# A change to a kernel

A Trainium2 kernel in raw Bass. Each change is traced through the code before it is run; then its result is given, and at the end why.

## The inputs

From the reference program:

~~~python
kernel_name = 'mk_hybrid_d1_jaxref_r8_64d692'
~~~

The reference program's inputs, by name, type and shape:

~~~text
L0_attn_a_x: float32 [16, 256, 128]
L0_attn_a_wq: float32 [128, 128]
L0_attn_a_bq: float32 [128]
L0_attn_a_wk: float32 [128, 128]
L0_attn_a_bk: float32 [128]
L0_attn_a_wv: float32 [128, 128]
L0_attn_a_bv: float32 [128]
L0_attn_a_wo: float32 [128, 128]
L0_attn_a_bo: float32 [128]
L0_attn_b_W_qkv: float32 [128, 384]
L0_attn_b_b_qkv: float32 [384]
L0_attn_b_W_proj: float32 [128, 128]
L0_attn_b_b_proj: float32 [128]
L0_ffn_Wr: float32 [128, 8]
L0_ffn_Wg: float32 [8, 128, 512]
L0_ffn_Wu: float32 [8, 128, 512]
L0_ffn_Wd: float32 [8, 512, 128]
~~~

## The kernel

This version passes the check below. Parts that the changes do not touch are left out, as marked.

~~~python
import math
import struct
from contextlib import ExitStack
import concourse.bass as bass
from concourse import mybir
F32 = mybir.dt.float32
BF16 = mybir.dt.bfloat16
I32 = mybir.dt.int32
ALU = mybir.AluOpType
ACT = mybir.ActivationFunctionType
AX_X = mybir.AxisListType.X
P = 128
B, T, D = 16, 256, 128
H, HD = 16, 8
NBLK = B * T // P
TERMS = 6
ROWS = TERMS * HD
E, HID = 8, 512
HB = HID // P
G = 2
HALF = NBLK // 2
SIZE = (16, 16)
BASE = (0, SIZE[0])
QUADS = (SIZE[0] // 4, SIZE[1] // 4)
TILES = 2 * NBLK + E - 1
OWN = 2 * SIZE[0] + E - 1
EARLY = 2 * SIZE[0] - E + 1
MIXED = OWN - EARLY
CST_DESC, CST_TILE, CST_HEAD, CST_TRIU = 0, E, E + TILES, E + TILES + P
# ... lines 30 to 35 left out
POS = [8 * (h // 8) + 4 * (h % 2) + (h % 8) // 2 for h in range(H)]
RING = 3
RSQRT_MAGIC = float(0x5F3759DF)
def blocks(n):
    return NBLK * (n // G) + BASE[n % G]
def quads(n):
    return blocks(n) // 4
def after(eng, sem, value):
    if isinstance(value, int) and value <= 0:
        return
    eng.wait_ge(sem, value)
class Layer:
    pass
def build(nc, A, out):
    with ExitStack() as ctx:
# ... lines 51 to 63 left out
        x = sb("x", [P, NBLK, D])
        cst = sb("cst", [P, CST_COLS])
        mean_rstd = sb("mean_rstd", [P, NBLK, 2])
        bn6 = sb("bn6", [P, NBLK, 6])
        nwt = sb("nwt", [P, 3, NBLK])
# ... lines 69 to 71 left out
        ones_row = sb("ones_row", [1, T])
# ... lines 73 to 79 left out
        vp = [sb(f"vp{r}", [P, 2, H, 32]) for r in range(RING)]
# ... lines 81 to 85 left out
        rden = sb("rden", [P, H])
# ... lines 87 to 90 left out
        junk = sb("junk", [P, 3, T])
        st = sb("st", [P, 4])
        row = sb("row", [1, 56])
        prow = sb("prow", [1, 8, H])
        half = sb("half", [1, 2, H])
        scb = [sb(f"scb{r}", [P, 2, H]) for r in range(RING)]
        neg_shift = [sb(f"neg_shift{r}", [8, 2]) for r in range(RING)]
        wg = sb("wg", [P, E * HID])
        wu = sb("wu", [P, E * HID])
        wd = sb("wd", [P, E * HID])
        wr = sb("wr", [P, E])
        xn = sb("xn", [P, NBLK, D])
        pT_rows = pT[:].rearrange("p a (b c) -> p (a b) c", c=D)
        def gathered(g, pair):
            return pT_rows[:, pair, :] if g == 0 else xn[:, pair, :]
# ... lines 106 to 109 left out
        lg = sb("lg", [P, SIZE[0], E])
        ea = sb("ea", [P, SIZE[0], E])
        eb = sb("eb", [P, SIZE[0], E])
        pick = [sb(f"pick{i}", [P, SIZE[0], E]) for i in range(2)]
        pickb = sb("pickb", [P, SIZE[0], E], BF16)
        counts = sb("counts", [P, 2, SIZE[0], E])
        v12 = sb("v12", [P, 3, SIZE[0]])
        e1 = sb("e1", [P, SIZE[0]])
        slotf = sb("slotf", [P, 2, SIZE[0]])
        slot = [sb(f"slot{g}", [P, 2, SIZE[g]], I32) for g in range(G)]
        wgt = [sb(f"wgt{g}", [P, 2, SIZE[g]]) for g in range(G)]
# ... lines 121 to 127 left out
        cmpt = sb("cmpt", [1, max(OWN, TILES - EARLY), E])
        tef = sb("tef", [1, TILES])
        tem = sb("tem", [1, TILES])
        te = sb("te", [1, TILES], I32)
        xin = [sb(f"xin{i}", [P, D]) for i in range(2)]
        xTt = [sb(f"xTt{i}", [P, P]) for i in range(2)]
        sg = [sb(f"sg{i}", [P, HID]) for i in range(2)]
        wgc = [sb(f"wgc{i}", [P, HID]) for i in range(2)]
        wuc = [sb(f"wuc{i}", [P, HID]) for i in range(2)]
        hT = [sb(f"hT{i}", [P, HB, P]) for i in range(2)]
        ysb = [sb(f"ysb{i}", [P, D]) for i in range(2)]
        xg = dram("xg", (TILES * P, D))
        eo = dram("eo", (TILES * P, D))
# ... lines 141 to 150 left out
        s_chain = sem("s_chain")
# ... lines 152 to 160 left out
        r_sem = {n: sem("R_" + n) for n in ["xn", "T_ps", "T", "lg_ps", "lg", "d12", "e12", "pickb", "cnt_ps", "cnt",
                                            "slots", "x"]}
        r_scat = [sem(f"R_scat{g}") for g in range(G)]
        r_gat = [sem(f"R_gat{q}") for q in range(NBLK // 4)]
        f_sem = {n: sem("F_" + n) for n in ["T_ps", "xT", "wg", "wu", "g", "u", "silu", "h", "y_ps", "y"]}
# ... lines 166 to 172 left out
        SEMS = ["w", "w_vo", "wp", "bcol_ps", "bcol", "xs", "xT_ps", "xT", "qk_ps", "qk", "split", "scr_w", "stack",
                "S", "mx", "mxu", "mT", "m1", "m2", "mscr", "mrow", "ST", "exp", "pT", "PV", "oT", "tO_ps",
                "rden", "on", "onT_ps", "onT", "y", "x1", "v_ps", "v",
# ... lines 176 to 189 left out
        LA = layer("A", True)
        LB = layer("B", False)
        LB.s["pT"] = LB.s["exp"]
        def kcols(L):
            return 384 if L.causal else 512
        def pe_setup(pe, L):
# ... lines 196 to 198 left out
            for o in range(2):
                last = nc.tensor.matmul(psM[:, o:o + 1], L.b_perm[0:1, o, :], ones_row[0:1, 0:1],
# ... lines 201 to 236 left out
        def pe_step(pe, L, j, c, P_, V_, S_, T_, O_):
# ... lines 238 to 259 left out
            def out_transposes(qb):
                for q in range(4):
                    last = nc.tensor.transpose(psN[:, q * P:(q + 1) * P], oT[:, q, qb * P:(qb + 1) * P], ident[:])
                last.then_inc(s["tO_ps"], 1)
# ... lines 264 to 274 left out
            for h in range(H):
# ... lines 276 to 291 left out
                if S_:
                    if h == 0:
                        after(pe, s["stack"], 64 * (bS + 1))
                    after(pe, s["mx"], 16 * bS + h - 1)
                    last_s = scores(0)
                if T_:
                    if h % 8 == 0:
                        after(pe, s["mrow"], 32 * (2 * bT + h // 8 + 1))
                    after(pe, s["exp"], 16 * bT + h - 1)
# ... lines 301 to 314 left out
                if h == 1:
                    if T_:
                        after(pe, s["mxu"] if L.causal else s["mx"], (2 if L.causal else 16) * (bT + 1))
                        after(pe, s["x1"], 2 * bO)
# ... lines 319 to 321 left out
                if h == 1 and S_ and not L.causal:
                    after(pe, s["pool"], PCH * (j - 1))
                    after(pe, s["v"], bS)
                    after(pe, s["row"], 4 * j if P_ else 4 * min(j, B))
                    nc.tensor.matmul(psM[:, 0:2 * H], ones_row[0:1, 0:P],
                                     prow[0:1, 0:2, :].rearrange("p a h -> p (a h)"),
                                     start=True, stop=True, skip_group_check=True)
                    for u in range(2):
                        last = nc.tensor.matmul(psM[0:8, 2 * H + u:2 * H + u + 1],
                                                prow[0:1, 2, 8 * u:8 * u + 8], ones_row[0:1, 0:1],
# ... lines 332 to 337 left out
                if h == 12 and V_:
# ... lines 339 to 343 left out
                    else:
                        after(pe, s["qk"], 2 * B)
# ... lines 346 to 354 left out
                if h == 4 and O_:
# ... lines 356 to 358 left out
                    else:
                        after(pe, s["x1"], 2 * bO)
# ... lines 361 to 365 left out
                if h == 9 and S_:
                    after(pe, s["mxu"] if L.causal else s["mx"], 2 * bS + 1 if L.causal else 16 * bS + 8)
                    after(pe, s["qk"], 2 * (j + 1) if P_ else 2 * B)
# ... lines 369 to 372 left out
                if h == 11 and O_:
                    after(pe, s["x1"], 2 * bO + 1)
# ... lines 375 to 381 left out
        def act_setup(act, L):
            act.wait_ge(L.s["bcol_ps"], 1)
            nc.scalar.activation(L.b_col[:], psM[:, 0:2], ACT.Copy).then_inc(L.s["bcol"], 1)
            act.wait_ge(L.s["bcol"], 1)
        def act_xT(act, L, j):
            after(act, L.s["xT_ps"], j + 1)
            after(act, L.s["v_ps"], j - 2)
            nc.scalar.activation(xT[j % 3][:], psM[:, 0:T], ACT.Copy).then_inc(L.s["xT"], 1)
# ... lines 390 to 401 left out
        def act_sum(act, L, j, i):
# ... lines 403 to 408 left out
            nc.scalar.activation(junk[:, i - 1, :], src, ACT.Square if i == 1 else ACT.Abs,
                                 accum_out=st[:, i:i + 1]).then_inc(s["col"], 1)
        def act_step(act, L, j, c, P_, V_, S_, T_, O_):
# ... lines 412 to 415 left out
            def split_copy(i):
# ... lines 417 to 420 left out
                nc.scalar.activation(part[:, :, i, :], src[:], ACT.Copy).then_inc(s["split"], 1)
            def high_max(b, u, ring):
                after(act, s["mT"], 2 * b + u + 1)
                after(act, s["mscr"], 16 * (2 * b + u))
                if L.causal:
                    nc.scalar.activation(mrow[0:8, 0, :], (psM, psN)[u][0:8, 0:T], ACT.Copy).then_inc(s["m1"], 1)
# ... lines 427 to 430 left out
            def evac_oT(b, half):
                after(act, s["PV"], 4 * b + 2 * half + 2)
                after(act, s["tO_ps"], 2 * b)
                nc.scalar.activation(oT[:, 2 * half:2 * half + 2, :], psO[half][:].rearrange("p (a t) -> p a t", a=2),
                                     ACT.Copy).then_inc(s["oT"], 1)
            def evac_onT(qb):
                after(act, s["onT_ps"], 2 * bO + qb + 1)
                after(act, s["y"], 2 * bO + qb)
                nc.scalar.activation(onT[:], psN[:, 0:P], ACT.Copy).then_inc(s["onT"], 1)
            for h in range(H):
# ... lines 441 to 456 left out
                if T_:
# ... lines 458 to 460 left out
                    if L.causal:
                        nc.scalar.activation(pT[:, g % 8, 0:cols], psT[g % 2][:, 0:cols], ACT.Exp,
                                             scale=float(HD) ** -0.5).then_inc(s["exp"], 1)
                    else:
                        i = POS[g]
                        r = (c - 3) % 3
                        nc.scalar.activation(pT[:, g % 8, 0:cols], psT[g % 2][:, 0:cols], ACT.Exp,
                                             scale=scb[r][:, 0, i:i + 1],
                                             bias=scb[r][:, 1, i:i + 1]).then_inc(s["exp"], 1)
# ... lines 470 to 485 left out
        def dve_xs(dve, L, j):
            after(dve, L.s["xT_ps"], j)
            for k in range(2):
                blk = 2 * j + k
                ins = nc.vector.tensor_scalar(xs[:, k, :].unsqueeze(1), x[:, bass.ds(blk, 1), :],
                                              mean_rstd[:, bass.ds(blk, 1), 0:1].rearrange("p a b -> p (a b)"),
                                              mean_rstd[:, bass.ds(blk, 1), 1:2].rearrange("p a b -> p (a b)"),
# ... lines 493 to 519 left out
        def dve_step(dve, L, j, c, P_, V_, S_, T_, O_):
# ... lines 521 to 523 left out
            C_ = not L.causal and 0 <= j - 1 < B
# ... lines 525 to 536 left out
            def normalise(qb):
                after(dve, s["tO_ps"], 2 * bO + qb + 1)
# ... lines 539 to 542 left out
                nc.vector.tensor_tensor(out=on[:].rearrange("p (h c) -> p h c", c=HD), in0=o4[:, :, 0:HD],
                                        in1=rden[:].unsqueeze(2).to_broadcast([P, H, HD]),
                                        op=ALU.mult).then_inc(s["on"], 1)
            def residual(qb):
                after(dve, s["y"], 2 * bO + qb + 1)
                after(dve, s["xb"], bO + 1)
                blk = x[:, bass.ds(2 * bO + qb, 1), :]
                nc.vector.tensor_tensor(out=blk, in0=blk, in1=psN[:, P:2 * P].unsqueeze(1),
                                        op=ALU.add).then_inc(s["x1"], 1)
            for h in range(H):
                if L.causal and ((h == 8 and S_) or (h == 0 and T_)):
                    b, u = (bS, 0) if h == 8 else (bT, 1)
                    after(dve, s["mx"], 16 * b + 8 * u + 8)
# ... lines 556 to 558 left out
                if S_:
# ... lines 560 to 568 left out
                    nc.vector.tensor_reduce(mx3[:, u, 0:n, pos:pos + 1].rearrange("p a b -> p (a b)"),
                                            psS[h % 2][:, 0:kcols(L)].rearrange("p (a k) -> p a k", a=n),
                                            AX_X, ALU.max).then_inc(s["mx"], 1)
# ... lines 572 to 581 left out
                if h == 1 and S_ and not L.causal:
                    r = (c - 2) % 3
                    after(dve, s["bc_ps"], j - 1)
                    after(dve, s["exp"], 16 * (j - 5) + 16)
                    nc.vector.tensor_copy(scb[r][:].rearrange("p a h -> p (a h)"),
                                          psM[:, 0:2 * H]).then_inc(s["bc"], 1)
                    nc.vector.tensor_copy(neg_shift[r][:], psM[0:8, 2 * H:2 * H + 2]).then_inc(s["bc"], 1)
# ... lines 589 to 617 left out
        def pool_chain(pool, L, b):
# ... lines 619 to 621 left out
            inf_x = row[0:1, 48:49].to_broadcast([1, H])
# ... lines 623 to 651 left out
        def pool_step(pool, L, j, c, P_, V_, S_, T_, O_):
# ... lines 653 to 666 left out
            if not L.causal and 0 <= j - 1 < B:
# ... lines 668 to 672 left out
            if not L.causal:
                L.pool_hook(pool, j, H)
            if L.causal and T_:
                for h in range(H):
                    after(pool, s["exp"], 16 * bT + h + 1)
# ... lines 678 to 708 left out
        def sp_step(sp, L, j, c, P_, V_, S_, T_, O_):
# ... lines 710 to 722 left out
            stack = 0 <= j - 1 < B
# ... lines 724 to 737 left out
        def pipeline(step, eng, L, first=0):
            def flags(j):
                return [0 <= j < B] + [0 <= j - d < B for d in (2, 2, 3, 4)]
            for j in range(first, B + 4):
# ... lines 742 to 764 left out
        def tiles_done(p, l, count):
            return 16 * (l * ((TILES + 1 - p) // 2) + (count + 1 - p) // 2)
        def ffn_over(eng, l):
            eng.wait_ge(f_sem["y"], TILES * (l + 1))
            for i in range(2):
                eng.wait_ge(f_st[i], tiles_done(i, l, TILES))
        def layer_over(eng, L):
            s = L.s
            for name, count in (("x1", 2 * B), ("y", 2 * B), ("exp", 16 * B), ("PV", 4 * B), ("oT", 2 * B),
                                ("onT", 2 * B), ("stack", 64 * B), ("mrow", 64 * B), ("v", B), ("split", 4 * B),
                                ("pT", 16 * B)):
                eng.wait_ge(s[name], count)
# ... lines 777 to 781 left out
        AHEAD = TILES - 10
# ... lines 783 to 788 left out
        ROUTE_LN, ROUTE_T, ROUTE_LG, ROUTE_PICK, ROUTE_CNT, ROUTE_SUM, ROUTE_BASE, ROUTE_SLOT = 0, 1, 2, 3, 4, 5, 6, 7
        POOL_COPIES = ROUTE_SLOT + 2
# ... lines 791 to 804 left out
        def dve_tokens(dve, n, lo, hi):
            for k in range(lo, hi):
                nc.vector.tensor_scalar(xn[:, k, :], x[:, k, :], mean_rstd[:, k, 0:1], mean_rstd[:, k, 1:2],
                                        ALU.subtract, ALU.mult).then_inc(r_sem["xn"], 1)
        def pe_tokens(pe, n, i):
            g, r = n % G, r_sem
# ... lines 811 to 817 left out
        def pe_logits(pe, n, i):
            r = r_sem
# ... lines 820 to 825 left out
        def pe_counts(pe, n):
            r, w = r_sem, SIZE[n % G] * E
# ... lines 828 to 832 left out
        def pe_route(pe, l, k):
            n, free = 2 * l + 1, l * TILES + k + 1
            if k in (ROUTE_T, ROUTE_LG, ROUTE_CNT):
                pe.wait_ge(f_sem["xT"], free)
            if k == ROUTE_T:
                pe_tokens(pe, n, QUADS[1] - 1)
            if k == ROUTE_LG:
                pe_logits(pe, n, QUADS[1] - 1)
            if k == ROUTE_CNT:
                pe_counts(pe, n)
            for b in range(2 if l == 0 else 0):
                if k in (AHEAD_XT[b], AHEAD_QK[b], AHEAD_QSUM[b], AHEAD_ROWS[b]):
                    pe.wait_ge(f_sem["xT"], min(free, (l + 1) * TILES))
                if k == AHEAD_XT[b]:
                    pe_xT(pe, LB, b)
                if k == AHEAD_QK[b]:
                    pe_qk(pe, LB, b)
                if k == AHEAD_QSUM[b]:
                    pe_qsum(pe, LB, b)
                if k == AHEAD_ROWS[b]:
                    pe_rows(pe, LB, b)
        def act_tokens(act, n, i):
            r = r_sem
            act.wait_ge(r["T_ps"], quads(n) + i + 1)
            after(act, r["lg_ps"], quads(n) + max(i - 3, 0))
            nc.scalar.activation(xnT[i % 4][:], psM[:], ACT.Copy).then_inc(r["T"], 1)
        def act_weights(act, n):
            r = r_sem
            act.wait_ge(r["d12"], n + 1)
            size = SIZE[n % G]
            nc.scalar.activation(e1[:, 0:size], v12[:, 2, 0:size], ACT.Exp).then_inc(r["e12"], 1)
# ... lines 864 to 871 stand in the diff
                if k == AHEAD_QK[b]:
                    act_sum(act, LB, b, 3)
                    act_qk(act, LB, b, 0)
                    act_qk(act, LB, b, 1)
                if k == AHEAD_ABS[b]:
                    act_abs(act, LB, b)
                    act_sum(act, LB, b, 1)
                if k == AHEAD_QSUM[b]:
                    act_sum(act, LB, b, 2)
        def dve_counts(dve, n):
            r = r_sem
            dve.wait_ge(r["cnt_ps"], n + 1)
            size = SIZE[n % G]
            nc.vector.tensor_copy(counts[:, :, 0:size, :],
                                  psM[:, 0:2 * size * E].rearrange("p (a k e) -> p a k e", a=2, e=E)).then_inc(r["cnt"], 1)
            dve.wait_ge(r["cnt"], n + 1)
        def dve_logits(dve, n, lo, hi, count):
            r = r_sem
            dve.wait_ge(r["lg_ps"], quads(n) + hi)
            c0, c1 = 4 * E * lo, 4 * E * hi
            nc.vector.tensor_copy(lg[:].rearrange("p k e -> p (k e)")[:, c0:c1],
                                  logit_bank(n, hi - 1)[:, c0:c1]).then_inc(r["lg"], 1)
            dve.wait_ge(r["lg"], count)
        def dve_route(dve, l, k):
# ... lines 896 to 901 stand in the diff
            if k == ROUTE_LG:
                dve_logits(dve, n, QUADS[1] - 1, QUADS[1], LG_COPIES[n] + 2)
            if k == ROUTE_PICK:
                dve_pick(dve, n, 0, late, SIZE[1])
                dve_pick(dve, n, 1, late, SIZE[1])
# ... lines 907 to 913 stand in the diff
                dve_route_part(dve, n, 4)
                dve_route_part(dve, n, 5)
            if k == ROUTE_SLOT:
                dve_route_part(dve, n, 6)
            if k == ROUTE_SLOT + 1:
                dve_route_part(dve, n, 7)
            if k == ROUTE_SLOT + 2:
                dve_route_part(dve, n, 8)
            for b in range(2 if l == 0 else 0):
                if k == AHEAD_QSUM[b]:
                    dve_qmax(dve, LB, b)
                if k == AHEAD_ROWS[b]:
                    dve_rows(dve, LB, b)
            if l == 0 and k == AHEAD_ROWS[0] + 2:
                dve_seed(dve, LB, 0)
        def dve_pick(dve, n, i, lo, hi):
            shape = [P, hi - lo, E]
            desc = cst[:, CST_DESC:CST_DESC + E].unsqueeze(1).to_broadcast(shape)
            lgs, ea_, pick_ = (t[:, lo:hi, :] for t in (lg, ea, pick[i]))
            v, last = v12[:, i, lo:hi], slotf[:, 0, lo:hi]
            link(nc.vector.tensor_reduce(v, lgs, AX_X, ALU.max))
            link(nc.vector.tensor_tensor(out=ea_, in0=lgs, in1=v.unsqueeze(2).to_broadcast(shape), op=ALU.is_equal))
            link(nc.vector.tensor_tensor(out=ea_, in0=ea_, in1=desc, op=ALU.mult))
            link(nc.vector.tensor_reduce(last, ea_, AX_X, ALU.max))
# ... lines 938 to 942 left out
        def dve_picked(dve, n):
            size = SIZE[n % G]
            nc.vector.tensor_tensor(out=pickb[:, 0:size, :], in0=pick[0][:, 0:size, :], in1=pick[1][:, 0:size, :],
                                    op=ALU.add).then_inc(r_sem["pickb"], 1)
            nc.vector.tensor_tensor(out=v12[:, 2, 0:size], in0=v12[:, 1, 0:size], in1=v12[:, 0, 0:size],
                                    op=ALU.subtract).then_inc(r_sem["d12"], 1)
        def dve_route_part(dve, n, stage):
            g = n % G
            r = r_sem
            size = SIZE[g]
# ... lines 953 to 1026 left out
            if stage == 7:
# ... lines 1028 to 1030 left out
                nc.vector.tensor_copy(slot[g][:], sf).then_inc(r["slots"], 1)
# ... lines 1032 to 1037 left out
            if stage == 8 and g == 0:
# ... lines 1039 to 1043 left out
                link(nc.vector.tensor_scalar(tef[:, 0:EARLY], tef[:, 0:EARLY], float(E - 1), float(HID),
                                             ALU.min, ALU.mult))
                nc.vector.tensor_copy(te[:, 0:EARLY], tef[:, 0:EARLY]).then_inc(r["slots"], 1)
            if stage == 8 and g == 1:
                passed(2, EARLY, TILES)
# ... lines 1049 to 1054 left out
                link(nc.vector.tensor_scalar(late, late, float(E - 1), float(HID), ALU.min, ALU.mult))
                nc.vector.tensor_copy(te[:, EARLY:], late).then_inc(r["slots"], 1)
        def pool_scatter(pool, n, pair):
            g, k, i = n % G, pair // 2, pair % 2
            if pair == 0:
                pool.wait_ge(r_sem["slots"], 2 * n + 1)
            nc.gpsimd.indirect_dma_start(
                xg, bass.IndirectOffsetOnAxis(ap=slot[g][:, i, k:k + 1], axis=0),
                xn[:, BASE[g] + k, :], None).then_inc(r_scat[g], 16)
        def pool_gather(pool, n, pair):
            g, k, i = n % G, pair // 2, pair % 2
            if pair == 0:
                for p in range(2):
                    pool.wait_ge(f_st[p], tiles_done(p, n // G, (OWN, TILES)[g]))
            if pair == (2 * HALF, 0)[g]:
                for q in range(G):
                    pool.wait_ge(r_scat[q], 16 * 2 * SIZE[q] * (n // G + 1))
            nc.gpsimd.indirect_dma_start(
                gathered(g, pair), None, eo[0:(OWN, TILES)[g] * P, :],
                bass.IndirectOffsetOnAxis(ap=slot[g][:, i, k:k + 1], axis=0)
                ).then_inc(r_gat[(BASE[g] + k) // 4], 16)
        def pool_ffn(pool, l):
            n0 = l * TILES
            pool.wait_ge(r_sem["slots"], 4 * l + 2)
            for t in range(POOL_COPIES):
                e = expert(pool, l, t)
# ... lines 1081 to 1087 stand in the diff
                pool_gather(pool, 2 * l, pair)
            if l == 0:
                pool_xb(pool, LB, 0)
                pool_split(pool, LB, 0)
                pool_xb(pool, LB, 1)
                pool_chain(pool, LB, 0)
                pool_split(pool, LB, 1)
        def dve_add_expert(g, k, i):
            blk = x[:, BASE[g] + k, :]
            nc.vector.scalar_tensor_tensor(out=blk, in0=gathered(g, 2 * k + i), scalar=wgt[g][:, i, k:k + 1],
                                           in1=blk, op0=ALU.mult, op1=ALU.add).then_inc(r_sem["x"], 1)
        def dve_combine_0(dve, l, k):
            if k % 4 == 0:
                dve.wait_ge(r_gat[k // 4], 16 * 8 * (l + 1))
            dve_add_expert(0, k, 0)
            dve.wait_ge(r_sem["x"], 2 * (NBLK * l + k) + 1)
            dve_add_expert(0, k, 1)
        def dve_combine_1(dve, l, q):
            dve.wait_ge(r_gat[QUADS[0] + q], 16 * 8 * (l + 1))
            for i in range(2):
                for k in range(4 * q, 4 * q + 4):
                    dve_add_expert(1, k, i)
                dve.wait_ge(r_sem["x"], 2 * blocks(2 * l + 1) + 8 * q + 4 * (i + 1))
        def tile_loop(step, eng, l, before=None, behind=None):
            for k in range(TILES + 2):
# ... lines 1113 to 1117 left out
        def live(k, d):
            return 0 <= k + d < TILES
        def expert(eng, l, t):
            if t == EARLY:
                eng.wait_ge(r_sem["slots"], 4 * l + 4)
            return eng.value_load(te[0:1, t:t + 1], min_val=0, max_val=(E - 1) * HID)
        def pe_tile(pe, l, k, p):
            f, n0 = f_sem, l * TILES
            def tokens(t, p):
                after(pe, f_ld[p], tiles_done(p, l, t + 1))
                after(pe, f["xT"], n0 + t)
                if t == ROUTE_T + 1:
                    after(pe, r_sem["T"], quads(2 * l + 2))
                if t == ROUTE_LG + 1:
                    after(pe, r_sem["lg"], LG_COPIES[2 * l + 1] + 2)
                if t == ROUTE_CNT + 1:
                    after(pe, r_sem["cnt"], 2 * l + 2)
# ... lines 1135 to 1140 left out
                        after(pe, LB.s["qsum"], b + 1)
                    if t == AHEAD_ROWS[b] + 1:
                        after(pe, LB.s["row"], 4 * (b + 1))
                nc.tensor.transpose(psM[:, 0:P], xin[p][:], ident[:]).then_inc(f["T_ps"], 1)
            if k == 0:
                tokens(0, 0)
            if live(k, 0):
                after(pe, f["xT"], n0 + k + 1)
                after(pe, f["wg"], n0 + k + 1)
                after(pe, f["silu"], n0 + k - 1)
                for hb in range(HB):
                    cols = slice(hb * P, (hb + 1) * P)
                    last = nc.tensor.matmul(psS[p][:, cols], wgc[p][:, cols], xTt[p][:],
                                            start=True, stop=True, skip_group_check=True)
                last.then_inc(f["g"], 1)
                after(pe, f["wu"], n0 + k + 1)
                after(pe, f["h"], n0 + k - 1)
                for hb in range(HB):
                    cols = slice(hb * P, (hb + 1) * P)
                    last = nc.tensor.matmul(psT[p][:, cols], wuc[p][:, cols], xTt[p][:],
                                            start=True, stop=True, skip_group_check=True)
                last.then_inc(f["u"], 1)
            if live(k, 1):
                tokens(k + 1, 1 - p)
# ... lines 1165 to 1190 stand in the diff
                nc.scalar.activation(sg[p][:], psS[p][:], ACT.Silu).then_inc(f["silu"], 1)
            if live(k, 1):
                tokens(k + 1, 1 - p)
        def dve_tile(dve, l, k, p):
            f, n0 = f_sem, l * TILES
            def weights(t, p):
                if t < POOL_COPIES:
                    return
                e = expert(dve, l, t)
                after(dve, f["wg"], n0 + t)
                after(dve, f["g"], n0 + t - 1)
                nc.vector.tensor_copy(wgc[p][:], wg[:, bass.ds(e, HID)]).then_inc(f["wg"], 1)
            if k == 0:
                weights(0, 0)
            if live(k, -2):
                after(dve, f["y_ps"], n0 + k - 1)
                after(dve, f_st[p], tiles_done(p, l, k - 2))
                nc.vector.tensor_copy(ysb[p][:], psN[:, 0:P]).then_inc(f["y"], 1)
            if live(k, 1):
                weights(k + 1, 1 - p)
            if live(k, 0):
                after(dve, f["silu"], n0 + k + 1)
                after(dve, f["u"], n0 + k + 1)
                after(dve, f["y_ps"], n0 + k - 1)
                nc.vector.tensor_tensor(out=hT[p][:].rearrange("p a c -> p (a c)"), in0=sg[p][:], in1=psT[p][:],
                                        op=ALU.mult).then_inc(f["h"], 1)
        def sp_tile(sp, l, k, p):
            f, n0 = f_sem, l * TILES
            if k == 0:
                for t in range(2):
                    after(sp, f["T_ps"], n0)
                    sp.dma_start(xin[t][:], xg[t * P:(t + 1) * P, :]).then_inc(f_ld[t], 16)
            if live(k, 2):
                row0 = (k + 2) * P
                after(sp, f["T_ps"], n0 + k + 1)
                sp.dma_start(xin[p][:], xg[row0:row0 + P, :]).then_inc(f_ld[p], 16)
            if live(k, -2):
                row0 = (k - 2) * P
                after(sp, f["y"], n0 + k - 1)
                sp.dma_start(eo[row0:row0 + P, :], ysb[p][:]).then_inc(f_st[p], 16)
        block = ctx.enter_context(nc.Block())
        def load_layer(sp, L, weights, biases):
            for i, (w, b) in enumerate(zip(weights, biases)):
                done = L.s["w"] if i < 2 else L.s["w_vo"]
                sp.dma_start(L.w_in[:, i, :], w).then_inc(done, 16)
                row_ = b.rearrange("(a n) -> a n", a=1)
                sp.dma_start(L.b_in[0:1, i, :] if i < 2 else L.b_wide[:, i - 2, :],
                             row_ if i < 2 else row_.to_broadcast([P, D])).then_inc(done, 16)
        def sp_ffn(sp, l):
            def dispatched(g):
                sp.wait_ge(r_scat[g], 16 * 2 * SIZE[g] * (l + 1))
            dispatched(0)
            if l > 0:
                for q in range(NBLK // 4):
                    sp.wait_ge(r_gat[q], 16 * 8 * l)
            for k in range(TILES + 2):
                if l == 0 and k in (AHEAD + 6, AHEAD + 7):
                    sp_terms(sp, LB, 0, k - AHEAD - 6)
                if l == 0 and k in (AHEAD + 8, AHEAD + 9):
                    sp_stack(sp, LB, 0, k - AHEAD - 8)
                if k == EARLY - 2:
# ... lines 1252 to 1258 stand in the diff
                if l == 1 and j < 7:
                    lo, hi = {0: (0, 2), 1: (2, 4), H: (4, 7)}[h]
                    for pair in range(7 * (j - 2) + lo, min(7 * (j - 2) + hi, 2 * SIZE[1])):
                        pool_gather(pool, 1, pair)
                if l == 0 and (j, h) in FIRST_SCATTERS:
                    pair = FIRST_SCATTERS.index((j, h))
                    if pair == 0:
                        pool.wait_ge(s_zfill, 16 * 8)
# ... lines 1267 to 1272 stand in the diff
                    for k in range(SIZE[0]):
                        nc.gpsimd.tensor_scalar(xn[:, k, :], x[:, k, :], mean_rstd[:, k, 0:1], mean_rstd[:, k, 1:2],
                                                ALU.subtract, ALU.mult).then_inc(r_sem["xn"], 1)
                if l == 1 and j in (17, 18) and h == 0:
                    for i in range(H):
                        pool.wait_ge(s["exp"], 16 * (j - 3) + i + 1)
                        pool_scatter(pool, 2, 16 * (j - 17) + i)
            return hook
        def sp_beside(sp, j, point):
            experts = slice(2 * point, 2 * point + 2)
            if j in (3, 4):
                w, name = ((wg, "L0_ffn_Wg"), (wu, "L0_ffn_Wu"))[j - 3]
                sp.dma_start(w[:].rearrange("p (e h) -> p e h", e=E)[:, experts, :],
                             A[name].rearrange("e c h -> c e h")[:, experts, :]).then_inc(s_wffn, 16)
            if j == 5:
                for e in (2 * point, 2 * point + 1):
                    sp.dma_start(wd[:, e * HID:(e + 1) * HID].rearrange("p (k d) -> p k d", k=HB),
                                 A["L0_ffn_Wd"][e].rearrange("(k p) d -> p k d", p=P)).then_inc(s_wffn, 16)
            if j == 6:
                if point == 0:
                    sp.wait_ge(LA.s["bcol_ps"], 1)
                done = LB.s["w"] if point < 2 else LB.s["w_vo"]
                lo, hi = point * D, (point + 1) * D
                w = A["L0_attn_b_W_proj"] if point == 3 else A["L0_attn_b_W_qkv"][:, lo:hi]
# ... lines 1297 to 1303 left out
            if j in (13, 14):
                sp.wait_ge(s_zero, 1)
                part8 = 4 * (j - 13) + point
                t0, t1 = (TILES * part8 // 8, TILES * (part8 + 1) // 8)
                sp.dma_start(xg.rearrange("(t p) d -> p t d", p=P)[:, t0:t1, :],
                             zero[:].unsqueeze(1).to_broadcast([P, t1 - t0, D])).then_inc(s_zfill, 16)
        def pe_beside(l):
            L, n = (LA, LB)[l], 2 * l
            def hook(pe, j, h):
# ... lines 1313 to 1320 left out
                if l == 0 and j == 15:
                    if h == 0:
                        pe_tokens(pe, 0, 2)
                    if h == 1:
                        pe.wait_ge(r_sem["T"], 3)
                    if h == 3:
                        pe.wait_ge(L.s["xT"], B)
                        pe_tokens(pe, 0, 3)
                    if h == 4:
                        pe.wait_ge(r_sem["T"], 4)
# ... lines 1331 to 1337 left out
                    if h == 10:
                        pe.wait_ge(r_sem["lg"], 1)
# ... lines 1340 to 1342 left out
                if l == 0 and j == 16 and h == 0:
                    pe.wait_ge(r_sem["cnt"], 1)
                if l == 1 and j == 16:
                    if h == 2:
                        pe.wait_ge(L.s["v"], B - 2)
                        pe.wait_ge(L.s["bc"], 2 * (B - 1))
# ... lines 1349 to 1354 left out
                    if h == 10:
                        pe.wait_ge(r_sem["lg"], LG_COPIES[n] + 1)
                    if h == 11:
                        pe.wait_ge(L.s["m2"], 2 * (B - 1) - 1)
                        pe_counts(pe, n)
                        pe.wait_ge(r_sem["cnt"], n + 1)
                if j == 19 and h in (0, 2, 4):
                    if h == 0:
                        pe.wait_ge(L.s["v"], B)
                    pe_tokens(pe, n + 1, h // 2)
                if j == 19 and h in (3, 6, 9):
                    if h == 3:
                        pe.wait_ge(L.s["oT"], 2 * B - 1)
                    pe_logits(pe, n + 1, h // 3 - 1)
                if l == 0 and j == 19 and h == 10:
                    pe.wait_ge(r_sem["slots"], 2)
                    pe.wait_ge(r_sem["T"], quads(1) + 3)
                    pe_setup(pe, LB)
            return hook
        def act_beside(l):
            FIRST = ((14, 15), (15, 0), (15, 1), (15, 4))
            def hook(act, j, h):
                if l == 0 and (j, h) in FIRST:
                    act_tokens(act, 0, FIRST.index((j, h)))
                if l == 0 and j == 15 and h == 14:
                    act_weights(act, 0)
                if l == 1 and j == 16 and 3 <= h < 7:
                    act_tokens(act, 2, h - 3)
                if l == 1 and j == 16 and h == 11:
# ... lines 1384 to 1389 stand in the diff
        def dve_beside(l):
            n = 2 * l
            def hook(dve, j, h):
                x1 = (LA, LB)[l].s["x1"]
                if l == 0 and j == 1 and h == 1:
                    dve.wait_ge(s_xrest, 16)
                    dve_ln_stats(dve, 4, HALF, s_lnA)
                    dve.wait_ge(s_lnA, 2)
                if l == 0 and j == 5 and h == 0:
                    dve.wait_ge(s_xlast, 16)
                if l == 0 and j == 5:
                    dve_ln_at(dve, h, HALF, HALF, s_lnA, 3)
                if l == 0 and j == 1 and h == 15:
                    dve.wait_ge(s_mset, 2 * RING)
                    nc.vector.memset(half[0:1, 0, :], -0.5).then_inc(s_half, 1)
                    nc.vector.memset(half[0:1, 1, :], 1.5).then_inc(s_half, 1)
                    dve.wait_ge(s_cst, 16)
                    nc.vector.memset(onesb[:], 1.0).then_inc(s_half, 1)
# ... lines 1408 to 1413 stand in the diff
                    if h == 0:
                        dve.wait_ge(x1, HALF)
                    dve_ln_at(dve, h, 0, HALF, s_ln[0], 1)
                if l == 0 and j == 14:
                    if h % 4 == 1:
                        dve_tokens(dve, 0, h - 1, h + 3)
                if l == 0 and j == 15:
                    if h == 9:
                        dve_logits(dve, 0, 0, QUADS[0], 1)
                    if h in (10, 11):
                        dve_route_part(dve, 0, h - 10)
                    if h == 15:
                        dve_counts(dve, 0)
                        dve_route_part(dve, 0, 2)
                if l == 0 and j == 16 and h < 6:
                    dve_route_part(dve, 0, h + 3)
                if l == 1 and j == 14:
                    if h == 0:
                        dve.wait_ge(x1, SIZE[0])
                    dve_ln_at(dve, h, 0, SIZE[0], s_ln[2], 1)
                if l == 1 and j == 16 and h in (8, 9):
                    if h == 8:
                        dve_logits(dve, n, 0, QUADS[0], LG_COPIES[n] + 1)
                    dve_route_part(dve, n, h - 8)
                if l == 1 and j == 16 and h == 11:
                    dve_counts(dve, n)
                if l == 1 and j == 16 and h == 12:
                    dve_route_part(dve, n, 2)
                if l == 1 and j == 16 and 13 <= h < 16:
                    dve_route_part(dve, n, h - 10)
                if l == 1 and j == 17 and h < 3:
                    dve_route_part(dve, n, h + 6)
                if j == 18 and h in (6, 8):
                    if h == 6:
                        dve.wait_ge(x1, NBLK - 4)
                        dve_ln_stats(dve, SIZE[0], NBLK - 4, s_ln[n + 1])
                        dve.wait_ge(s_ln[n + 1], 1)
                    else:
                        dve_tokens(dve, n + 1, SIZE[0], NBLK - 4)
                if j == 19 and h == 10:
                    dve_logits(dve, n + 1, 0, QUADS[1] - 1, LG_COPIES[n + 1] + 1)
                    dve_pick(dve, n + 1, 0, 0, NBLK - 4 - BASE[1])
                if j == 19 and h == 13:
                    dve_pick(dve, n + 1, 1, 0, NBLK - 4 - BASE[1])
# ... lines 1458 to 1460 left out
        LA.sp_hook = sp_beside
        for l, L in enumerate((LA, LB)):
            L.pe_hook, L.act_hook, L.dve_hook, L.pool_hook = pe_beside(l), act_beside(l), dve_beside(l), pool_beside(l)
        def dve_behind(dve, l, k):
# ... lines 1465 to 1471 left out
            if l == 0:
                if at == 10:
                    dve.wait_ge(r_sem["x"], 2 * 4)
# ... lines 1475 to 1478 left out
                if at == 27:
                    dve.wait_ge(r_sem["x"], 2 * HALF)
# ... lines 1481 to 1486 left out
        def _(sp):
            sp.dma_start(x[:, 0:4, :], x_dram[:, 0:4, :]).then_inc(s_xin, 16)
            load_layer(sp, LA, [A["L0_attn_a_w" + c] for c in "qkvo"], [A["L0_attn_a_b" + c] for c in "qkvo"])
# ... lines 1490 to 1492 left out
            pipeline(sp_step, sp, LA)
# ... lines 1494 to 1496 left out
            for lo, hi in ((0, HALF),) + tuple((k, k + 4) for k in range(HALF, NBLK, 4)):
                sp.wait_ge(r_sem["x"], 2 * (NBLK + hi))
                sp.dma_start(out_dram[:, lo:hi, :], x[:, lo:hi, :]).then_inc(s_out, 16)
            sp.wait_ge(s_out, 16 * 5)
        @block.gpsimd
        def _(pool):
            nc.gpsimd.memset(ident[:], 0.0).then_inc(s_const, 1)
            nc.gpsimd.memset(trib[:], 0.0).then_inc(s_const, 1)
            pool.wait_ge(s_const, 2)
            nc.gpsimd.affine_select(out=ident[:], in_=ident[:], compare_op=ALU.not_equal, fill=1.0, base=0,
                                    pattern=[[-1, P]], channel_multiplier=1).then_inc(s_const, 1)
            nc.gpsimd.affine_select(out=trib[:], in_=trib[:], compare_op=ALU.is_ge, fill=NEG, base=0,
                                    pattern=[[-1, P]], channel_multiplier=1).then_inc(s_const, 1)
            for r in range(RING):
                if r == 0:
                    nc.gpsimd.memset(zero[:], 0.0).then_inc(s_zero, 1)
                ins = nc.gpsimd.memset(kst[r][:].rearrange("p t q -> p (t q)").bitcast(F32), MINUS_ONES)
            pipeline(pool_step, pool, LA)
            pool_ffn(pool, 0)
            pool.wait_ge(s_half, 2)
            pipeline(pool_step, pool, LB, 2)
            pool_ffn(pool, 1)
            for pair in range(2 * SIZE[1]):
                pool_gather(pool, 3, pair)
        @block.scalar
        def _(act):
# ... lines 1523 to 1531 stand in the diff
                    pipeline(act_step, act, LB, 2)
        @block.vector
        def _(dve):
            nc.vector.memset(ones_row[:], 1.0).then_inc(s_const_dve, 1)
            dve.wait_ge(s_xin, 16)
            dve_ln_stats(dve, 0, 4, s_lnA)
            dve.wait_ge(s_lnA, 1)
            dve.wait_ge(s_const, 4)
            nc.vector.tensor_copy(identb[:], ident[:]).then_inc(s_const_dve, 1)
# ... lines 1541 to 1551 stand in the diff
        def _(pe):
            pe.wait_ge(s_const, 4)
# ... lines 1554 to 1560 stand in the diff
                if l == 0:
                    ffn_over(pe, 0)
                    pipeline(pe_step, pe, LB, 2)
def constants():
    import numpy as np
    c = np.zeros((P, CST_COLS), np.float32)
    c[:, CST_DESC:CST_DESC + E] = E - np.arange(E)
    c[:, CST_TILE:CST_TILE + TILES] = P * np.arange(TILES)
    p = np.arange(P)
    c[:, CST_HEAD:CST_HEAD + P] = p[:, None] // HD == p[None, :] // HD
    c[:, CST_TRIU:CST_TRIU + P] = p[:, None] < p[None, :]
    return c
_INS = ['L0_attn_a_x', 'L0_attn_a_wq', 'L0_attn_a_bq', 'L0_attn_a_wk', 'L0_attn_a_bk', 'L0_attn_a_wv',
        'L0_attn_a_bv', 'L0_attn_a_wo', 'L0_attn_a_bo', 'L0_attn_b_W_qkv', 'L0_attn_b_b_qkv',
        'L0_attn_b_W_proj', 'L0_attn_b_b_proj', 'L0_ffn_Wr', 'L0_ffn_Wg', 'L0_ffn_Wu', 'L0_ffn_Wd']
_OUTS = [((16, 256, 128), 'float32')]
def kernel(**inputs):
    import numpy as _np
    import concourse.bacc as _bacc
    from concourse import mybir as _mybir
    from concourse.bass_utils import run_bass_kernel_spmd as _run
    nc = _bacc.Bacc("TRN2", target_bir_lowering=False, num_devices=1)
    arrays, args = {}, {}
    for name in _INS:
        a = _np.ascontiguousarray(inputs[name])
# ... lines 1586 to 1594 left out
~~~

## The check

Each version is built for the chip and then run in the instruction-level simulator with its race detector on. The run must end, and the outputs must be finite and agree with the reference within bounds. A version can fail by a data race, a semaphore race, a deadlock, NaN or inf, wrong values, a read of memory that it has not written, or a refusal by the build. The simulator fills memory that was never written with NaN and refuses most reads of bytes that still belong to an earlier tile.

## Change 1, to the kernel above

~~~diff
--- before.py
+++ after.py
@@ -864,8 +864,6 @@
         def act_route(act, l, k):
             if k == ROUTE_T:
                 act_tokens(act, 2 * l + 1, QUADS[1] - 1)
-            if k == ROUTE_CNT:
-                act_weights(act, 2 * l + 1)
             for b in range(2 if l == 0 else 0):
                 if k == AHEAD_XT[b]:
                     act_xT(act, LB, b)
@@ -896,6 +894,7 @@
             n = 2 * l + 1
             late = NBLK - 4 - BASE[1]
             if k == ROUTE_LN:
+                dve.wait_ge((LA, LB)[l].s["x1"], NBLK)
                 dve_ln_stats(dve, NBLK - 4, NBLK, s_ln[n])
                 dve.wait_ge(s_ln[n], 2)
                 dve_tokens(dve, n, NBLK - 4, NBLK)
@@ -907,7 +906,6 @@
                 dve_picked(dve, n)
             if k == ROUTE_CNT:
                 dve_counts(dve, n)
-                dve_route_part(dve, n, 2)
             if k == ROUTE_SUM:
                 dve_route_part(dve, n, 3)
             if k == ROUTE_BASE:
@@ -1081,7 +1079,10 @@
                 after(pool, f_sem["g"], n0 + t - 1)
                 nc.gpsimd.tensor_copy(wgc[t % 2][:], wg[:, bass.ds(e, HID)]).then_inc(f_sem["wg"], 1)
             for pair in range(2 * SIZE[1]):
-                pool.wait_ge(f_sem["y"], n0 + ROUTE_SLOT - 1 + pair // 2)
+                if pair % 2 == 0:
+                    pool.wait_ge(f_sem["y"], n0 + ROUTE_SLOT - 1 + pair // 2)
+                else:
+                    pool.wait_ge(f_sem["u"], n0 + ROUTE_SLOT + 1 + pair // 2)
                 pool_scatter(pool, 2 * l + 1, pair)
             for pair in range(2 * SIZE[0]):
                 pool.wait_ge(f_sem["y"], n0 + OWN + 2 * pair // 3 + 1)
@@ -1165,26 +1166,27 @@
             if live(k, -1):
                 e = expert(pe, l, k - 1)
                 after(pe, f["h"], n0 + k)
+                if k == 1:
+                    pe.wait_ge((LA, LB)[l].s["x1"], NBLK)
                 after(pe, f["y"], n0 + k - 1)
                 for hb in range(HB):
                     last = nc.tensor.matmul(psN[:, 0:P], hT[1 - p][:, hb, :], wd[:, bass.ds(e + hb * P, P)],
                                             start=(hb == 0), stop=(hb == HB - 1))
                 last.then_inc(f["y_ps"], 1)
+        def act_wuc(act, l, t):
+            e = expert(act, l, t)
+            after(act, f_sem["u"], l * TILES + t - 1)
+            nc.scalar.activation(wuc[t % 2][:], wu[:, bass.ds(e, HID)], ACT.Copy).then_inc(f_sem["wu"], 1)
         def act_tile(act, l, k, p):
             f, n0 = f_sem, l * TILES
             def tokens(t, p):
                 after(act, f["T_ps"], n0 + t + 1)
                 after(act, f["u"], n0 + t - 1)
                 nc.scalar.activation(xTt[p][:], psM[:, 0:P], ACT.Copy).then_inc(f["xT"], 1)
-            def weights(t, p):
-                e = expert(act, l, t)
-                after(act, f["u"], n0 + t - 1)
-                nc.scalar.activation(wuc[p][:], wu[:, bass.ds(e, HID)], ACT.Copy).then_inc(f["wu"], 1)
             if k == 0:
-                weights(0, 0)
                 tokens(0, 0)
-            if live(k, 1):
-                weights(k + 1, 1 - p)
+            if k > 0 and live(k, 1):
+                act_wuc(act, l, k + 1)
             if live(k, 0):
                 after(act, f["g"], n0 + k + 1)
                 after(act, f["h"], n0 + k - 1)
@@ -1252,7 +1254,8 @@
                     dispatched(1)
                 sp_tile(sp, l, k, k % 2)
         FIRST_SCATTERS = [(16, h) for h in range(6, H + 1, 2)]
-        FIRST_SCATTERS += [(j, h) for j in (17, 18) for h in range(1, H + 1) if h % 3 > 0]
+        FIRST_SCATTERS += [(17, h) for h in range(1, H + 1) if h % 3 > 0]
+        FIRST_SCATTERS += [(18, h) for h in range(1, H + 1) if h % 4 > 0]
         def pool_beside(l):
             s = (LA, LB)[l].s
             def hook(pool, j, h):
@@ -1267,6 +1270,7 @@
                     pool_scatter(pool, 0, pair)
                 if l == 0 and j == 19 and h == 0:
                     for pair in range(len(FIRST_SCATTERS), 2 * SIZE[0]):
+                        pool.wait_ge(s["tO_ps"], 2 * B - 1 - 2 * (2 * SIZE[0] - 1 - pair))
                         pool_scatter(pool, 0, pair)
                 if l == 1 and j == 15 and h == 1:
                     pool.wait_ge(s_ln[2], 1)
@@ -1384,6 +1388,12 @@
                     act_weights(act, 2)
                 if j == 19 and h in (1, 3, 5):
                     act_tokens(act, 2 * l + 1, h // 2)
+                if j == 19 and h in (8, 10):
+                    if h == 8:
+                        act.wait_ge(r_sem["slots"], 4 * l + 2)
+                    act_wuc(act, l, (h - 8) // 2)
+                if j == 19 and h == 15:
+                    nc.scalar.activation(junk[0:1, 0, 0:1], ones_row[0:1, 0:1], ACT.Silu)
                 if l == 0 and j == 19 and h == 14:
                     act_setup(act, LB)
             return hook
@@ -1408,6 +1418,8 @@
                     nc.vector.tensor_copy(triu[:], cst[:, CST_TRIU:CST_TRIU + P]).then_inc(s_half, 1)
                 if l == 1 and (j, h) in ((4, 4), (5, 4), (6, 4), (7, 2)):
                     dve_combine_1(dve, 0, j - 4)
+                if l == 1 and (j, h) == (2, 12):
+                    dve_route_part(dve, 1, 2)
                 if l == 1 and j == 7:
                     dve_ln_at(dve, h, SIZE[0], SIZE[1], s_lnB, 3)
                 if l == 0 and j == 13:
@@ -1523,9 +1535,8 @@
             act_setup(act, LA)
             pipeline(act_step, act, LA)
             for l in range(2):
-                layer_over(act, (LA, LB)[l])
-                act.wait_ge(r_sem["slots"], 4 * l + 2)
                 tile_loop(act_tile, act, l, before=act_route)
+                act_weights(act, 2 * l + 1)
                 if l == 0:
                     ffn_over(act, 0)
                     act.wait_ge(r_sem["x"], 2 * HALF)
@@ -1541,11 +1552,11 @@
             dve_setup(dve, LA)
             pipeline(dve_step, dve, LA)
             for l in range(2):
-                layer_over(dve, (LA, LB)[l])
                 dve.wait_ge(r_sem["slots"], 4 * l + 2)
                 tile_loop(dve_tile, dve, l, before=dve_route, behind=dve_behind)
                 if l == 0:
                     pipeline(dve_step, dve, LB, 2)
+            dve_route_part(dve, 3, 2)
             for q in range(QUADS[1]):
                 dve_combine_1(dve, 1, q)
         @block.tensor
@@ -1554,7 +1565,9 @@
             pe_setup(pe, LA)
             pipeline(pe_step, pe, LA)
             for l in range(2):
-                layer_over(pe, (LA, LB)[l])
+                s = (LA, LB)[l].s
+                pe.wait_ge(s["exp"], 16 * B)
+                pe.wait_ge(s["mx"], 16 * B)
                 pe.wait_ge(r_sem["slots"], 4 * l + 2)
                 pe.wait_ge(LB.s["bcol"], 1)
                 tile_loop(pe_tile, pe, l, before=pe_route)
~~~

### Trace

1. Hunks in order.
- `act_route` loses `act_weights` (`e1`, `d12`, `e12`).
- `dve_route` gains an `x1` wait at `ROUTE_LN` and loses `dve_route_part(dve, n, 2)` at `ROUTE_CNT`.
- `pool_ffn` paces odd scatter pairs on `u`.
- `pe_tile` gains an `x1` wait at k == 1 before writing `psN`.
- `act_tile` loses `weights`; `act_wuc` replaces it for `wuc`, `wu`, `f["wu"]`.
- `FIRST_SCATTERS` is rebuilt, and the leftover scatters wait on `tO_ps`.
- The ACT hook at j == 19 copies `wuc` 0 and 1, and adds a one-element Silu into `junk`.
- The DVE hook runs stage 2 of n = 1 at (2, 12).
- ACT, DVE and PE drop `layer_over`. ACT drops its `slots` wait too and runs `act_weights` after the loop. DVE runs stage 2 of n = 3 after both loops. PE gets `exp` and `mx` waits in its place.

2. Routing weights. Can stage 2 wait on an `e12` that never comes? `dve_picked` raises `d12` during the tile loop. ACT finishes the loop, then `act_weights(act, 1)` waits `d12` >= 2 and raises `e12`. This precedes `ffn_over(act, 0)`, so it does not depend on the DVE hook at (2, 12). The LB pipeline starts at j = 2, so that hook is reached once, before the first `dve_combine_1` at (4, 4). For n = 3, `act_weights(act, 3)` follows the last loop, and DVE reaches stage 2 before `dve_combine_1(dve, 1, q)`. The body of stage 2 is left out; its place before both combines suits `wgt[1]`.

3. Could `e1` or `v12[:, 2]` be overwritten early? The next `act_weights` is n = 2 at LB (16, 11), and the next DVE pick for n = 2 is at j = 16. Both follow (2, 12) in DVE order or through `d12`. For n = 3 nothing follows. `act_weights` for n = 3 reads `v12` after `d12` >= 4. No overwrite appears in the printed lines.

4. Count of `wuc` copies. The hook makes t = 0 at h = 8 and t = 1 at h = 10. In the loop k = 0 makes none, k = 1 makes t = 2, k = 35 makes 36, k = 69 makes 70; `TILES` is 71. So `wu` rises 71 times per layer, in tile order, as PE's `after(pe, f["wu"], n0 + k + 1)` expects. The buffer `t % 2` matches `wuc[p]`.

5. Does layer 1 tile 0 overwrite `wuc[0]` while tile 70 reads it? `act_wuc` waits `u` >= 70 for t = 0, one less than tile 70's count of 71. However, ACT already passed `ffn_over(act, 0)`, which waits `y` >= 71, and PE issues tile 70's u matmuls before its y matmuls, with matmuls completing in program order. This closes there.

6. Is `te` ready at j = 19? The first copy waits `slots` >= 4l + 2, that is 2 and 6. Value 2 comes from n = 0 stages 7 and 8 at (16, 4) and (16, 5); value 6 from n = 2 at (17, 1) and (17, 2). DVE passes these without ACT's j = 19 work. As for `wu` itself, the wait on `s_wffn` is in left-out lines. Pool's `wgc` copies read `wg` after the same `slots` value without `layer_over`, but that alone does not settle `wu`.

7. The Silu writes `junk[0:1, 0, 0:1]`, and reads `ones_row[0:1, 0:1]`, written by DVE at the start and ordered before ACT through `pe_setup`'s matmul and `bcol_ps`. The other printed `junk` writer is `act_sum`, on ACT too. ACT's queue is strict FIFO, and between Silu and the next `act_sum` at the `AHEAD` tiles ACT waits on PE results derived from its own later outputs. The operand is legal SBUF.

8. PE without `layer_over`. First writes: `psM` at k = 0 by the token transpose. In layer 0 `bcol` >= 1 follows ACT's read; the PE hook also waits `T` for three quads before it calls `pe_setup`. In layer 1 `act_tokens` read `psM` at h 1, 3, 5, and their logits need `T`; the exact wait in `pe_logits` is left out. `psS` is read by the DVE max, closed by `mx` >= 256. `psT` is read by ACT exp, closed by `exp` >= 256. Both fire once per head, 16 × 16.

9. `psN` holds ACT's `onT` read and DVE's residual read of columns P to 2P; a bank conflict would follow if y came first. At k = 1, `pe.wait_ge((LA, LB)[l].s["x1"], NBLK)` asks for 32 = 2B residuals, the last attention readers. `psN` is not written at k = 0. From PE the wait needs only work that PE issued before the loop, so it cannot block itself.

10. The logits bank. `logit_bank` is left out; the j = 19 logits wait `oT` >= 31, which fits an evacuated `psO` bank. PE's next logits come at k = 2, after the k = 1 `x1` wait, while DVE's logits read at (19, 10) was finished through its `lg` wait. If it were another bank used at k = 0, the printed lines would not tell.

11. DVE without `layer_over`. At k = 0 it reads the last four blocks of `x`, and the new wait `x1` >= 32 orders its own residual writes before that; its ACT and PE inputs come through `silu`, `u`, `y_ps`. `xn` in layer 1 was consumed by DVE's own `dve_combine_1`. Later LB-ahead writes to `row`, `xT` and `xs` follow PE signals, and PE has waited `stack` to 1024, `mrow` to 1024 and `v` to 16 inside its pipeline. Buffers' DMA readers are thus covered transitively. `pT` is refilled by gathers only after `f_st` for 39 tiles, later than all PV matmuls.

12. Scatter pacing. Pair 1 waits `u` n0 + 8, pair 31 waits n0 + 23; pair 30 waits `y` n0 + 21. `EARLY` is 25 and SP blocks at k = 23 before loading tile 25, so tiles 0 to 24 are loaded and `u` reaches 25. Pool made its nine `wgc` copies first. No cycle.

13. First scatters: 6 + 11 + 12 = 29, leaving pairs 29, 30, 31 with `tO_ps` values 27, 29, 31. PE reaches 31 with its j = 19 transposes, total 32. Pool has no T work at j = 19, since j - 3 = 16, so PE does not need pool there. `dispatched(0)` still counts 32 scatters.

14. Weighing. No fault is found. The riskiest new access is PE writing `psS`, `psT` and `psN` right after attention, held by `exp`, `mx` and the k = 1 `x1` wait; the hidden `s_wffn` wait and logits bank leave residual doubt. The forecast is a pass.

Verdict before the run: it passes the check (chance of passing: 77 in 100).

### Result

The version passed the check.

## Why change 1 passed

A near version failed with a data race:

~~~text
RaceCondition: Single-core race (core 0)
READ(x) without proper synchronization with prior op WRITE(x) which is DVE instruction #820, but this READ is only synchronized with DVE instructions through #819.
Prior Instruction I-11717 : DVE TensorTensor wait:S[A_xb]>=16 out=[dt.float32@x_set+3968:[[4096, 128], [1, 128]]] in=[dt.float32@x_set+3968:[[4096, 128], [1, 128]], dt.float32@psN_set+128:[[512, 128], [1, 128]]] op=AluOpType.add  update:S[A_x1]++1
Current Instruction I-11722 : DVE BNStats out=[dt.float32@bn6_set+186:[[192, 128], [1, 6]]] in=[dt.float32@x_set+3968:[[4096, 128], [1, 128]]]  update:S[s_chain]++1
~~~

From that version to this one:

~~~diff
--- before.py
+++ after.py
@@ -895,4 +895,5 @@
             late = NBLK - 4 - BASE[1]
             if k == ROUTE_LN:
+                dve.wait_ge((LA, LB)[l].s["x1"], NBLK)
                 dve_ln_stats(dve, NBLK - 4, NBLK, s_ln[n])
                 dve.wait_ge(s_ln[n], 2)
~~~

The change drops `layer_over(dve, (LA, LB)[l])` from the Vector queue. Its list held `("x1", 2 * B)`, a wait for 32. What remains before the loop is `slots` >= 4l + 2, raised by Vector's own earlier routing stages, which says nothing about the last residual.

The last residual writes block 31 of `x`. At k == `ROUTE_LN`, which is 0, `dve_ln_stats(dve, NBLK - 4, NBLK, s_ln[n])` reads blocks 28 to 31. Both run on Vector.

The near version's message names that pair. I-11717 adds `psN` columns from 128 into `x` at 3968, which is 31 * 128, and raises `A_x1`; I-11722 is the `BNStats` read of the same block. Its reads are "only synchronized with DVE instructions through #819", while the write is #820.

The one line that differs, `dve.wait_ge((LA, LB)[l].s["x1"], NBLK)`, waits for 32 = 2B residuals, so block 31 is finished first. The rule that a queue's order does not finish a write comes from the message and from the Trainium skill's Vector engine page, which says the pipeline drain does not make a same-engine read after write safe. In the earlier kernel the `x1` entry of `layer_over` gave this order. How the near version would behave on a chip was not run.

The trace in hindsight. The forecast was right. Step 11 decided it: it saw that Vector reads the last four blocks at k = 0 and closed that with "the new wait `x1` >= 32". Step 9 closed the matching `psN` risk on the PE side. The pass settles the open doubts on `s_wffn` and the logits bank for the simulator. Steps 2 and 3 (the body of stage 2 and the pick for n = 2), step 6 (`s_wffn`), step 10 (`logit_bank`) and parts of steps 8 and 11 rested on left-out lines.

To carry over. When a whole-phase wait list is removed from an engine, check each entry that also ordered that engine's own writes before its own next reads, here `x1` at 2B for the last block of `x`.
